# A change to a kernel

A Trainium2 kernel in raw Bass. Each change is traced through the code before it is run; then its result is given, and at the end why.

## The inputs

The reference program's inputs, by name, type and shape:

~~~text
x: float32 [1, 512, 1024]
ctx_2048: float32 [1, 8192, 1024]
mask_BxSxS2_ff0: float32 [1, 512, 8192]
L0_xattn_Wq: float32 [1024, 1024]
L0_xattn_bq: float32 [1024]
L0_xattn_Wk: float32 [1024, 1024]
L0_xattn_bk: float32 [1024]
L0_xattn_Wv: float32 [1024, 1024]
L0_xattn_bv: float32 [1024]
L0_attn_Wq: float32 [1024, 1024]
L0_attn_Wk: float32 [1024, 256]
L0_attn_Wv: float32 [1024, 256]
L0_attn_Wproj: float32 [1024, 1024]
L0_attn_q_gain: float32 [16]
L0_attn_q_A: float32 [1024, 16]
L0_attn_q_B: float32 [16, 1024]
L0_attn_k_A: float32 [1024, 16]
L0_attn_k_B: float32 [16, 256]
L0_attn_v_A: float32 [1024, 16]
L0_attn_v_B: float32 [16, 256]
L0_attn_p_A: float32 [1024, 16]
L0_attn_p_B: float32 [16, 1024]
L0_ffn_router_weight: float32 [16, 1024]
L0_ffn_e_bias: float32 [16]
L0_ffn_w_up: float32 [16, 1024, 512]
L0_ffn_w_down: float32 [16, 512, 1024]
L0_ffn_shared_up: float32 [1024, 2048]
L0_ffn_shared_down: float32 [2048, 1024]
~~~

## The kernel

This version passes the check below. Parts that the changes do not touch are left out, as marked.

~~~python
from contextlib import ExitStack
import numpy as np
import concourse.bass as bass
from concourse import mybir
F32 = mybir.dt.float32
F32R = mybir.dt.float32r
I32 = mybir.dt.int32
ALU = mybir.AluOpType
ACT = mybir.ActivationFunctionType
AX = mybir.AxisListType
P = 128
T = 512
D = 1024
TB = T // P
DB = D // P
W = 512
# ... lines 17 to 19 left out
def matmul_3pass(out, lhs_hi, lhs_lo, rhs_hi, rhs_lo, first, last):
    def emit(pe):
        pe.matmul(out, lhs_hi, rhs_hi, start=first, stop=False)
        pe.matmul(out, lhs_hi, rhs_lo, start=False, stop=False)
        return pe.matmul(out, lhs_lo, rhs_hi, start=False, stop=last)
    return emit
class Memory:
    def __init__(self, nc, stack):
        self.nc, self.stack = nc, stack
    def sb(self, name, shape, dt=F32, stack=None):
        return (stack or self.stack).enter_context(self.nc.sbuf_tensor(name, shape, dt))
    def psum(self, name, shape, dt=F32, stack=None):
        return (stack or self.stack).enter_context(self.nc.psum_tensor(name, shape, dt))
    def sem(self, name):
        return self.stack.enter_context(self.nc.semaphore(name))
# ... lines 35 to 39 left out
class LayerNorm:
# ... lines 41 to 46 left out
    def half_stats(self, dve, x, stats, tb, h):
        dve.bn_stats(stats[:, tb, h, :], x[:, tb, h * W:(h + 1) * W]).then_inc(self.bn_done, 1)
# ... lines 49 to 67 left out
def cross_projections(nc, m, ins, resid, QT, K, V, raw, at, kv_loaded, ident, ln):
# ... lines 69 to 79 left out
    xt_ready, xt_hi_done, xt_lo_done = m.sem("a_xt_ready"), m.sem("a_xt_hi"), m.sem("a_xt_lo")
# ... lines 81 to 83 left out
    with ExitStack() as stage:
        sb = lambda *a: m.sb(*a, stack=stage)
# ... lines 86 to 91 left out
        tmp = at("a_tmp", [P, 2, W], F32, "s_sb", 4096)
        bank = m.psum("a_banks", [P, 8, W], stack=stage)
        xT_hi = V_hi[:, 1, :, :].rearrange("p b n -> p (b n)").rearrange("p (e t) -> p e t", t=T)
        xT_lo = V_lo[:, 1, :, :].rearrange("p b n -> p (b n)").rearrange("p (e t) -> p e t", t=T)
        def w_buf(t, w):
            return t[:, 1, 4 * (w % 2):4 * (w % 2) + 4, :]
        def out_tile(o, hi):
# ... lines 99 to 103 left out
            return (V_hi if hi else V_lo)[:, 0, i, (g - 4) * W:(g - 3) * W]
        with nc.Block() as block:
# ... lines 106 to 127 left out
            def _(pe):
                pe.wait_ge(ident_done, 2)
                for n in range(2 * TB):
                    t, h = divmod(n, 2)
                    pe.wait_ge(ln.xn_done, t + 1)
                    if n >= 2:
                        pe.wait_ge(xt_lo_done, n - 1)
# ... lines 135 to 139 left out
                pe.wait_ge(xt_lo_done, 2 * TB)
                for w in range(HALVES):
                    g, h = divmod(w, 2)
                    pe.wait_ge(w_split, w + 1)
                    for i in range(4):
# ... lines 145 to 147 left out
                        for j in range(4):
                            e = 4 * h + j
                            if g < 4:
                                lhs = [w_buf(x, w)[:, j, i * P:(i + 1) * P] for x in (K_hi, K_lo)]
                                rhs = [xT_hi[:, e, :], xT_lo[:, e, :]]
                            else:
                                lhs = [x[:, e, i * P:(i + 1) * P] for x in (xT_hi, xT_lo)]
                                rhs = [w_buf(x, w)[:, j, :] for x in (K_hi, K_lo)]
                            mm = matmul_3pass(bank[:, 4 * (g % 2) + i, :], *lhs, *rhs,
                                              first=e == 0, last=e == DB - 1)(pe)
# ... lines 158 to 162 left out
            def _(act):
                def weights_hi(w):
# ... lines 165 to 170 left out
                    act.activation(w_buf(K_hi, w), raw[:, w % 2, :].rearrange("p (e n) -> p e n", n=W),
                                   ACT.Copy).then_inc(w_hi_done, 1)
                weights_hi(0)
                weights_hi(1)
                for n in range(2 * TB):
                    t, h = divmod(n, 2)
                    act.wait_ge(xt_ready, n + 1)
                    act.activation(xT_hi[:, 4 * h:4 * h + 4, t * P:(t + 1) * P],
                                   bank[:, 6 + n % 2, :].rearrange("p (e t) -> p e t", t=P),
                                   ACT.Copy).then_inc(xt_hi_done, 1)
                for g in range(GROUPS):
                    if 2 * g + 2 < HALVES:
                        weights_hi(2 * g + 2)
                    for o in range(4 * g, 4 * g + 4):
                        act.wait_ge(biased, o + 1)
                        act.activation(out_tile(o, True), tmp[:, o % 2, :], ACT.Copy).then_inc(out_hi, 1)
# ... lines 187 to 189 left out
            def _(dve):
                def weights_lo(w):
                    dve.wait_ge(w_hi_done, w + 1)
                    dve.tensor_tensor(w_buf(K_lo, w), raw[:, w % 2, :].rearrange("p (e n) -> p e n", n=W),
# ... lines 194 to 199 left out
                for n in range(2 * TB):
                    t, h = divmod(n, 2)
                    dve.wait_ge(xt_hi_done, n + 1)
                    dst = (slice(None), slice(4 * h, 4 * h + 4), slice(t * P, (t + 1) * P))
                    dve.tensor_tensor(xT_lo[dst], bank[:, 6 + n % 2, :].rearrange("p (e t) -> p e t", t=P),
                                      f32(xT_hi[dst]), ALU.subtract).then_inc(xt_lo_done, 1)
# ... lines 206 to 208 left out
                for g in range(GROUPS):
                    if 2 * g + 2 < HALVES:
                        weights_lo(2 * g + 2)
                    for o in range(4 * g, 4 * g + 4):
# ... lines 213 to 216 left out
                        psum = bank[:, 4 * (g % 2) + i, :]
                        if g < 2:
                            op = dve.tensor_scalar(tmp[:, o % 2, :], psum, b_cols[:, o:o + 1], SCALE,
                                                   ALU.add, ALU.mult)
                        elif g < 4:
                            op = dve.tensor_scalar(tmp[:, o % 2, :], psum, b_cols[:, o:o + 1], None, ALU.add)
                        else:
                            op = dve.tensor_tensor(tmp[:, o % 2, :], psum, bv_rows[:, (g - 4) * W:(g - 3) * W],
                                                   ALU.add)
                        op.then_inc(biased, 1)
                        dve.wait_ge(out_hi, o + 1)
                        dve.tensor_tensor(out_tile(o, False), tmp[:, o % 2, :], f32(out_tile(o, True)),
                                          ALU.subtract).then_inc(out_lo, 1)
                    if 2 * g + 3 < HALVES:
                        weights_lo(2 * g + 3)
H, HKV, HD = 16, 4, 64
GROUP = H // HKV
RANK = 16
RMS_EPS = float(np.finfo(np.float32).eps)
MASKED = -1e30
PAIRS = H // 2
UNITS = TB * PAIRS
PIECES = 3 * TB
CHUNKS = 16
STEPS = TB * CHUNKS
SPLITS = STEPS - TB
BODY = 2 * TB
Y_BANK, FILL_BANK = 4, 5
MINC = 2 * T // P
MAXC = (2 * T - 16) // P + 16
# ... lines 247 to 252 stand in the diff
    V_hi, V_lo = V
    PT_hi, PT_lo = PT
    names = """masked rowmax newmax stats_ready exp_done pt_ready pt_hi pt_lo pv_ready acc_done sum_done
        kv_hi kv_split recip zeros_done y_cleared scores_ready""".split()
    b = {n: m.sem("b_" + n) for n in names}
    mask_loaded = [m.sem(f"b_mask_loaded{i}") for i in range(4)]
    names = """tab_loaded consts_done causal_done ab_loaded p_loaded table_hi table_split
        xt_ready xt_hi xt_lo w_hi w_split group_done lr_ready lr_hi lr_lo
        out_ready piece_out ms_done rms_done gain_done gained normed cos_done sin_done
        rotated qk_ready qk_read v_step vss vnorm vn_done
        s_ready s_masked s_max s_exp pt_ready pt_act pt_dve y_ready recip_done y_done
        yv dot along y_out ab_ready ab_added add_done""".split()
    s = {n: m.sem("c_" + n) for n in names}
    with ExitStack() as stage:
        sb = lambda *a: m.sb(*a, stack=stage)
        neg_rowmax = sb("b_neg_rowmax", [P, 2])
        neg_max = sb("b_neg_max", [P, 2, TB])
        change = sb("b_change", [P, TB])
        alpha = sb("b_alpha", [P, TB])
        rowsum = sb("b_rowsum", [P, TB])
        total = sb("b_total", [P, TB])
        stats, mean_var = sb("c_stats", [P, TB, 2, 6]), sb("c_mean_var", [P, TB, 2])
        rstd, consts = sb("c_rstd", [P, TB]), sb("c_consts", [P, 3])
        cos, sin = sb("c_cos", [P, TB, HD // 2]), sb("c_sin", [P, TB, HD // 2])
        gain, causal = sb("c_gain", [P, H]), sb("c_causal", [P, P])
        stack_mask = sb("c_stack_mask", [P, 5])
        vss, ms = sb("c_vss", [P, TB * HKV]), sb("c_ms", [P, 3, 8])
        s_neg_max, s_rowsum, recip = sb("c_neg_max", [P, 2, 2]), sb("c_rowsum", [P, 2, 2]), sb("c_recip", [P, 4, 2])
        dots = sb("c_dots", [P, 2, GROUP])
        bank = m.psum("b_banks", [P, 8, W], stack=stage)
        S_ps, T_ps = bank[:, 0:2, :], bank[:, 2:4, :]
        zeros = at("c_zeros", [P, D], F32, "lr")
        lr_s, lr_lo = at("c_lr_s", [P, T], F32R, "lr"), at("c_lr_lo", [P, T], F32R, "lr", 2048)
        qT, y = at("c_qT", [P, PAIRS, T], F32, "QT_hi"), at("c_y", [P, TB, D], F32, "QT_lo")
        A_raw, A_hi, A_lo = (at("c_A_raw", [P, DB, P], F32, "QT_hi"), at("c_A_hi", [P, DB, P], F32R, "QT_hi", 4096),
                             at("c_A_lo", [P, DB, P], F32R, "QT_hi", 8192))
        B_raw = at("c_B_raw", [P, 3, W], F32, "QT_hi", 12288)
        B = at("c_B", [P, 3, 2, W], F32R, "QT_lo", 4096)
        B_m, B_s = B[:, :, 0, :], B[:, :, 1, :]
        p_s = at("c_p_s", [P, 2, D], F32R, "QT_lo", 4096)
        kT = at("c_kT", [P, HKV, T], F32, "V_hi1")
        lr_hi = at("c_lr_hi", [P, T], F32R, "V_hi1")
        v_sb, vn = at("c_v", [P, TB, HKV * HD], F32, "V_hi1", 8192), at("c_vn", [P, TB, HKV * HD], F32, "V_hi1", 12288)
        piece = at("c_piece", [P, 3, W], F32, "V_lo1")
        sq, cosp = at("c_sq", [P, 2, W], F32, "V_lo1", 6144), at("c_cosp", [P, 2, W], F32, "V_lo1", 10240)
        along = at("c_along", [P, 2, GROUP * HD], F32, "V_lo1", 14336)
        p_sb, pT_sb = at("c_probs", [P, 2, 2, W], F32, "s_sb"), at("c_PT", [P, 2, 2, W], F32, "PT")
        p_raw, p_hi = at("c_p_raw", [P, 2, D], F32, "s_sb"), at("c_p_hi", [P, 2, D], F32R, "PT")
        v_sq = at("c_v_sq", [P, TB * HKV * HD], F32, "PT")
        xT_hi, xT_lo = (x[:, 0, :, :].rearrange("p b n -> p (b n)").rearrange("p (e t) -> p e t", t=T)
                        for x in (V_hi, V_lo))
        blocks = lambda ap: ap.rearrange("p (e t) -> p e t", t=P)
        def O_ps(u):
            return bank[:, 4 + 2 * (u % 2):6 + 2 * (u % 2), :].rearrange("p h n -> p (h n)")
        def split_tile(hi, u):
            par, q = (u // TB + 1) % 2, u % TB
            k, v = (K_hi, V_hi) if hi else (K_lo, V_lo)
            if q < 2:
                return k[:, par, 4 * q:4 * q + 4, :]
            return v[:, par, 2 * (q - 2):2 * (q - 2) + 2, :]
        def raw_tile(u):
            n = W if u % TB < 2 else D
# ... lines 315 to 321 left out
        def w_raw(w):
            return raw[:, w % 2, :].rearrange("p (e n) -> p e n", n=W)
# ... lines 324 to 330 left out
        def xt_bank(n):
# ... lines 332 to 335 left out
            return bank[:, Y_BANK if n % 2 == 0 else FILL_BANK, :]
# ... lines 337 to 344 left out
        def turn_bank(j):
            return bank[:, j % 2 if j < 8 else Y_BANK, :]
# ... lines 347 to 363 left out
        def passes(engine, step, after):
# ... lines 365 to 369 left out
            last = STEPS - BODY
            for u in range(BODY):
                step(last, u, last + u)
            after(STEPS)
        with nc.Block() as block:
            @block.sync
            def _(sp):
# ... lines 377 to 403 left out
                for i in range(2):
                    sp.dma_start(F["s_raw"][:, i, :], ins["shared_w"][i]).then_inc(d[f"s_loaded{i}"], 16)
            @block.gpsimd
            def _(pool):
# ... lines 408 to 443 left out
                def quarter(q):
                    t, g = divmod(q, HKV)
                    rows = along[:, q % 2, :].rearrange("p (a d) -> p a d", d=HD)
# ... lines 447 to 452 left out
                    pool.tensor_tensor(rows, y[:, t, g * GROUP * HD:(g + 1) * GROUP * HD].rearrange(
                        "p (a d) -> p a d", d=HD), unit, ALU.mult).then_inc(s["yv"], 1)
                    pool.wait_ge(s["dot"], q + 1)
                    pool.tensor_tensor(rows, unit, dots[:, q % 2, :].unsqueeze(2).to_broadcast([P, GROUP, HD]),
# ... lines 457 to 475 left out
                def tables():
                    pool.wait_ge(s["out_ready"], PIECES)
                    pool.wait_ge(s["qk_ready"], PIECES)
                    for dst, src in ((F["rw"], ins["router_w"]), (F["tok_id"][:, :], ins["tok_id"]),
                                     (F["iota"], ins["iota"].to_broadcast([P, P])),
                                     (F["rank"][:, :], ins["rank"].to_broadcast([P, E])),
                                     (F["e_bias"][:, :], ins["e_bias"].to_broadcast([P, E]))):
                        pool.dma_start(dst, src).then_inc(d["tab_loaded"], 16)
                    pool.memset(F["ones"], 1.0).then_inc(d["consts_done"], 1)
                    pool.memset(F["zero16"][:, :], 0.0).then_inc(d["consts_done"], 1)
                    pool.wait_ge(d["consts_done"], 2)
                    pool.affine_select(out=F["below"], in_=F["ones"], compare_op=ALU.is_gt, fill=0.0,
                                       base=0, pattern=[[1, P]], channel_multiplier=-1).then_inc(d["consts_done"], 1)
                for q in range(3, 16):
# ... lines 490 to 494 left out
                    if q == 12:
                        ln.rstd(pool, 2, mean_var, rstd, consts, 1)
                        pool.wait_ge(s["xt_ready"], 2 * TB + 2 * 2 + 2)
                        pool.memset(f32(F["rw_pair"]), 0.0).then_inc(d["consts_done"], 1)
# ... lines 499 to 501 left out
            def _(pe):
                def scores(base, u, known):
# ... lines 504 to 508 left out
                    for f in range(DB):
                        mm = matmul_3pass(S_ps[:, u % 2, :],
                                          QT_hi[:, f, qb * P:(qb + 1) * P], QT_lo[:, f, qb * P:(qb + 1) * P],
                                          K_hi[:, par, f, :], K_lo[:, par, f, :],
                                          first=f == 0, last=f == DB - 1)(pe)
# ... lines 514 to 522 left out
                def values(base, u, known):
# ... lines 524 to 529 left out
                    for k in range(4):
                        for h in range(2):
                            mm = matmul_3pass(bank[:, 4 + 2 * (u % 2) + h, :],
                                              PT_hi[:, u % 2, k * P:(k + 1) * P],
                                              PT_lo[:, u % 2, k * P:(k + 1) * P],
                                              V_hi[:, par, k, h * W:(h + 1) * W],
                                              V_lo[:, par, k, h * W:(h + 1) * W],
                                              first=k == 0, last=k == 3)(pe)
# ... lines 538 to 564 left out
                def project(g, t, first, last, out):
                    rows = slice(t * P, (t + 1) * P)
                    for e in range(first, last):
                        pe.wait_ge(s["w_split"], 2 * g + e // 4 + 1)
                        mm = matmul_3pass(out, xT_hi[:, e, rows], xT_lo[:, e, rows],
# ... lines 570 to 572 left out
                def low_rank():
# ... lines 574 to 576 left out
                    for e in range(DB):
                        mm = matmul_3pass(bank[:, 6, :], A_hi[:, e, :], A_lo[:, e, :], xT_hi[:, e, :], xT_lo[:, e, :],
                                          e == 0, e == DB - 1)(pe)
                    mm.then_inc(s["lr_ready"], 1)
                def project_low(g, t):
                    out, rows = piece_bank(TB * g + t), slice(t * P, (t + 1) * P)
# ... lines 583 to 585 left out
                    mm = pe.matmul(out, lr_s[:, rows], B_s[:, g, :], start=False, stop=g == 0)
                    if g:
                        mm = pe.matmul(out, lr_lo[:, rows], B_m[:, g, :], start=False, stop=True)
# ... lines 589 to 635 left out
                def heads_scores(u):
# ... lines 637 to 647 left out
                    for h in range(2):
                        rows = slice(HD * h, HD * h + HD)
                        mm = pe.matmul(s_banks(u)[:, h, 0:n], qT[rows, p, qb * P:(qb + 1) * P],
                                       kT[rows, 2 * p // GROUP, 0:n], start=True, stop=True)
# ... lines 652 to 664 left out
                def heads_values(u):
# ... lines 666 to 672 left out
                    for h in range(2):
                        for k in range(keys):
                            mm = pe.matmul(bank[:, Y_BANK, h * HD:(h + 1) * HD],
# ... lines 676 to 678 left out
                def weights_low(i):
# ... lines 680 to 683 left out
                    pe.matmul(bank[:, Y_BANK, :], p_s[0:3 * RANK, 0, e * P:(e + 1) * P],
                              p_s[0:3 * RANK, 1, (w // 2 - 3) * W:(w // 2 - 2) * W],
# ... lines 686 to 729 left out
                def output(o, first, last):
                    t, c = divmod(o, 2)
                    if first == 0:
# ... lines 733 to 735 left out
                    mm = project(3 + c, t, first, last, out_bank(o))
                    if last == DB:
# ... lines 738 to 740 left out
                    if st < UNITS:
                        heads_scores(st)
                    if 1 <= st <= UNITS:
                        heads_transpose(st - 1)
                    if st >= 2:
                        heads_values(st - 2)
                    fill(st, 0)
                    slot(2 * st + 1)
                    fill(st, 1)
                def turn_xn(t):
                    pe.wait_ge(ln.xn_done, 2 * TB + t + 1)
                    for h in range(2):
                        n = 2 * t + h
                        if n >= 4:
                            pe.wait_ge(d["xt_lo_done"], n - 3)
                        for i in range(4):
                            e = 4 * h + i
                            mm = pe.transpose(xn_bank(n)[:, i * P:(i + 1) * P], F["xn"][:, t, e * P:(e + 1) * P],
                                              ident[:, :])
                        mm.then_inc(d["xt_ready"], 1)
                output(5, 4, DB)
                pe.wait_ge(s["y_done"], UNITS)
                turn_y(3)
                turn_xn(0)
                turn_xn(1)
# ... lines 766 to 771 stand in the diff
                act.wait_ge(b["zeros_done"], 1)
                act.dma_start(y_dram[MINC * P:, :].rearrange("(c p) d -> p c d", p=P),
                              zeros[:, :].unsqueeze(1).to_broadcast([P, MAXC - MINC, D])
                              ).then_inc(b["y_cleared"], 16)
                def pt_hi(base, u, known):
                    act.wait_ge(b["pt_ready"], base + (u + 1))
                    if known >= 2:
                        act.wait_ge(b["pv_ready"], base + (u - 1))
                    act.activation(PT_hi[:, u % 2, :], T_ps[:, u % 2, :], ACT.Copy).then_inc(b["pt_hi"], 1)
                def weights_hi(w):
                    raw_loaded(act, w % 2, w // 2 + (w >= 2))
                    if w < 4:
                        act.wait_ge(b["scores_ready"], STEPS if w >= 2 else SPLITS)
                    else:
                        act.wait_ge(s["group_done"], w // 2 - 1)
                    if w >= 6:
                        act.wait_ge(s["ab_added"], 4 * (w - 5))
                    act.activation(w_piece(K_hi, w), w_raw(w), ACT.Copy).then_inc(s["w_hi"], 1)
                def step(base, u, known):
                    qb = u % TB
                    if known >= 1:
                        pt_hi(base, u - 1, known - 1)
                    act.wait_ge(b["stats_ready"], base + (u + 1))
                    if known >= TB:
                        act.activation(alpha[:, qb:qb + 1], change[:, qb:qb + 1], ACT.Exp)
                    act.activation(s_sb[:, u % 4, :], s_sb[:, u % 4, :], ACT.Exp,
                                   bias=neg_max[:, (u // TB) % 2, qb:qb + 1],
                                   accum_out=rowsum[:, qb:qb + 1]).then_inc(b["exp_done"], 1)
                    if known < SPLITS:
# ... lines 801 to 803 left out
                        act.activation(split_tile(True, u), raw_tile(u), ACT.Copy).then_inc(b["kv_hi"], 1)
# ... lines 805 to 807 left out
                def xt_hi(n):
# ... lines 809 to 813 left out
                    act.activation(xt_tile(xT_hi, n), blocks(xt_bank(n)), ACT.Copy).then_inc(s["xt_hi"], 1)
                def take_piece(j):
# ... lines 816 to 824 left out
                    act.activation(piece[:, j % 3, 0:n], piece_bank(j)[:, 0:n], ACT.Copy)
                    if j < TB:
                        act.activation(v_sb[:, j, :], piece_bank(j)[:, n:2 * n], ACT.Copy)
                    for h in range(heads(j)):
                        cols = slice(h * HD, (h + 1) * HD)
# ... lines 830 to 832 left out
                def turned_piece(j):
# ... lines 834 to 837 left out
                    act.activation(dst, blocks(turn_bank(j)), ACT.Copy).then_inc(s["qk_read"], 1)
                def pt_act(u):
# ... lines 840 to 843 left out
                    act.activation(pT_sb[:, u % 2, 0, 0:n], bank[:, 0, 0:n], ACT.Copy).then_inc(s["pt_act"], 1)
# ... lines 845 to 861 left out
                act.activation(A_hi[:, :, :], A_raw[:, :, :], ACT.Copy).then_inc(s["table_hi"], 1)
                act.activation(B_m[:, :, :], B_raw[:, :, :], ACT.Copy).then_inc(s["table_hi"], 1)
# ... lines 864 to 868 left out
                act.activation(lr_hi[:, :], bank[:, 6, :], ACT.Copy).then_inc(s["lr_hi"], 1)
# ... lines 870 to 882 left out
                act.activation(p_hi[0:3 * RANK, :, :], p_raw[0:3 * RANK, :, :], ACT.Copy).then_inc(s["table_hi"], 1)
# ... lines 884 to 917 left out
                def xn_hi(n):
                    act.wait_ge(d["xt_ready"], n + 1)
                    act.activation(xt_tile(F["xT_hi"], n), blocks(xn_bank(n)), ACT.Copy).then_inc(d["xt_hi_done"], 1)
                def shared_hi(i):
                    act.wait_ge(d[f"s_loaded{i}"], 16)
                    act.wait_ge(s["out_ready"], PIECES + 2 * TB - 1)
                    act.activation(F["s_hi"][:, i, :], F["s_raw"][:, i, :], ACT.Copy).then_inc(d["s_hi"], 1)
# ... lines 925 to 930 left out
                act.activation(F["rw_pair"][:, :, 0:E], F["rw"], ACT.Copy).then_inc(d["rw_hi_done"], 1)
# ... lines 932 to 939 left out
            def _(dve):
# ... lines 941 to 1025 left out
                def xt_lo(n):
                    dve.wait_ge(s["xt_hi"], n + 1)
                    dve.tensor_tensor(xt_tile(xT_lo, n), blocks(xt_bank(n)), f32(xt_tile(xT_hi, n)),
                                      ALU.subtract).then_inc(s["xt_lo"], 1)
                def turn_by_cos(j):
# ... lines 1031 to 1033 left out
                    if j >= TB:
                        first = 8 * (j // TB - 1)
                        dve.tensor_tensor(scale, scale, gain[:, first:first + 8], ALU.mult).then_inc(s["gained"], 1)
# ... lines 1037 to 1092 left out
                def take_y(u):
# ... lines 1094 to 1098 left out
                    dve.tensor_tensor(y[:, qb, p * P:(p + 1) * P].rearrange("p (h d) -> p h d", d=HD),
                                      bank[:, Y_BANK, 0:P].rearrange("p (h d) -> p h d", d=HD),
# ... lines 1101 to 1106 left out
                def take_along(q):
                    t, g = divmod(q, HKV)
                    cols = slice(g * GROUP * HD, (g + 1) * GROUP * HD)
# ... lines 1110 to 1112 left out
                def weights_add(i):
# ... lines 1114 to 1116 left out
                    block = raw[:, w % 2, (i % 4) * W:(i % 4 + 1) * W]
                    dve.wait_ge(s["ab_ready"], i + 1)
                    dve.tensor_tensor(block, block, bank[:, Y_BANK, :], ALU.add).then_inc(s["ab_added"], 1)
                def add_out(o):
                    t, c = divmod(o, 2)
                    dve.wait_ge(s["out_ready"], PIECES + o + 1)
                    dve.tensor_tensor(resid[:, t, c * W:(c + 1) * W], resid[:, t, c * W:(c + 1) * W],
# ... lines 1124 to 1129 left out
                def third_norm(t):
                    if t == 0:
                        dve.wait_ge(s["w_split"], 10)
                    ln.norm(dve, 2, resid, F["xn"], mean_var, rstd, t)
                def xn_lo(n):
                    dve.wait_ge(d["xt_hi_done"], n + 1)
                    dve.tensor_tensor(xt_tile(F["xT_lo"], n), blocks(xn_bank(n)), f32(xt_tile(F["xT_hi"], n)),
                                      ALU.subtract).then_inc(d["xt_lo_done"], 1)
                def shared_lo(i):
                    dve.wait_ge(d["s_hi"], i + 1)
                    dve.tensor_tensor(F["s_lo"][:, i, :], F["s_raw"][:, i, :], f32(F["s_hi"][:, i, :]),
# ... lines 1141 to 1248 left out
                dve.tensor_tensor(F["rw_pair"][:, :, 2 * E:3 * E], F["rw"], f32(F["rw_pair"][:, :, 0:E]),
                                  ALU.subtract).then_inc(d["rw_split"], 1)
# ... lines 1251 to 1262 left out
F = 2048
# ... lines 1264 to 1282 left out
def ffn_semaphores(m):
    names = """s_loaded0 s_loaded1 s_hi s_split s_split_pool unit_ready unit_relu unit_square unit_hi unit_lo unit_added
        tab_loaded consts_done xt_ready xt_hi_done xt_lo_done rw_hi_done rw_split logits_ready lg_read
# ... lines 1286 to 1290 left out
def ffn_tiles(m, at, stage):
    F = {"xT_hi": at("d_xT_hi", [P, DB, T], F32R, "QT_hi"), "xT_lo": at("d_xT_lo", [P, DB, T], F32R, "s_sb"),
         "aT_hi": at("d_aT_hi", [P, 4, T], F32R, "V_hi"), "aT_lo": at("d_aT_lo", [P, 4, T], F32R, "V_hi", 8192),
# ... lines 1294 to 1299 left out
         "a_e": at("e_a", [P, W], F32, "V_lo1", 8192), "r_e": at("e_relu", [P, W], F32, "V_lo1", 10240),
         "r_u": at("d_relu", [P, W], F32, "V_lo1", 12288), "a_u": at("d_square", [P, W], F32, "V_lo1", 14336),
# ... lines 1302 to 1306 left out
         "rank": m.sb("d_rank", [P, E], stack=stage), "tok_id": m.sb("d_tok_id", [P, TB], stack=stage),
         "e_bias": m.sb("d_e_bias", [P, E], stack=stage), "zero16": m.sb("d_zero16", [P, E], stack=stage)}
    F["xn"] = F["e_raw"]
    F["rw_pair"] = F["e_hi"][:, 2, :].rearrange("p (e n) -> p e n", n=P)
    F["rw"] = F["xg"][:, T:T + DB * E].rearrange("p (e n) -> p e n", n=E)
    F["ones"], F["below"], F["iota"] = (F["a_e"][:, i * P:(i + 1) * P] for i in range(3))
    return F
def ffn(nc, m, ins, resid, ident, xn_dram, y_dram, ln, out, s, F):
    rows_loaded = [m.sem(f"d_rows{t}") for t in range(TB)]
    with ExitStack() as stage:
        sb = lambda *a: m.sb(*a, stack=stage)
        xT_hi, xT_lo, aT_hi, aT_lo = F["xT_hi"], F["xT_lo"], F["aT_hi"], F["aT_lo"]
        s_hi, s_lo, s_raw = F["s_hi"], F["s_lo"], F["s_raw"]
        e_hi, e_lo, e_raw = F["e_hi"], F["e_lo"], F["e_raw"]
        r_u, a_u, r_e, a_e = F["r_u"], F["a_u"], F["r_e"], F["a_e"]
        xg, y_sb = F["xg"], F["y_sb"]
        idx = sb("e_idx", [P, 1], I32)
        xgT_hi, xgT_lo, eaT_hi, eaT_lo = F["xgT_hi"], F["xgT_lo"], F["eaT_hi"], F["eaT_lo"]
        rank, tok_id, e_bias, zero16 = F["rank"], F["tok_id"], F["e_bias"], F["zero16"]
        slots_i, weights = sb("slots_i", [P, TOPK, TB], I32), sb("weights", [P, TOPK, TB])
        tokens_i, meta = sb("tokens_i", [P, NC, 1], I32), sb("meta", [P, NC + 2, 1], I32)
        small = lambda n: sb(n, [P, TB, EG])
        gmax, gscore, gleft, gkey, gpick, gmask = (small("d_gmax"), small("d_gscore"), small("d_gleft"),
                                                   small("d_gkey"), small("d_gpick"), small("d_gmask"))
        lg_lo = sb("d_lg_lo", [P, TB, E])
        top, wsum = sb("d_top", [P, TB]), sb("d_wsum", [P, TB])
        chunks, chunk_end = sb("d_chunks", [P, E]), sb("d_chunk_end", [P, E])
        first_slot = sb("d_first_slot", [P, E])
        kt = lambda n: sb(n, [P, TOPK, TB])
        pos, slot, chunk, lane = kt("d_pos"), kt("d_slot"), kt("d_chunk"), kt("d_lane")
        is_chunk = sb("d_is_chunk", [P, TOPK * TB, NC])
        expert = sb("d_expert", [P, NC])
        xn, rw_pair, ones, below, iota = F["xn"], F["rw_pair"], F["ones"], F["below"], F["iota"]
        score, biased, left, key, mask, pick0, pick1 = (
            r_e[:, i * TB * E:(i + 1) * TB * E].rearrange("p (t e) -> p t e", e=E) for i in range(7))
        pick = [pick0, pick1]
        lT = xg[:, 0:T]
        ended = xg[:, T + DB * E:T + DB * E + NC * E].rearrange("p (c e) -> p c e", e=E)
# ... lines 1345 to 1351 stand in the diff
        tok_ps = bank[:, 6, 256:256 + NC]
        blocks = lambda ap: ap.rearrange("p (e t) -> p e t", t=P)
        wide = lambda ap: ap.rearrange("p (e n) -> p e n", n=W)
        def shared_place(i):
            if 4 <= i < 12:
                return e_hi[:, i - 4, :], e_lo[:, i - 4, :]
            if i >= 28:
                return e_hi[:, i - 28, :], e_lo[:, i - 28, :]
            return s_hi[:, i % SHARED_RING, :], s_lo[:, i % SHARED_RING, :]
        def shared_piece_free(eng, i, before_last=None):
            if i == 6:
                eng.wait_ge(s["logits_ready"], 1)
            elif 12 <= i < 16:
                eng.wait_ge(s["unit_ready"], i - 11)
            elif 16 <= i < 20:
                eng.wait_ge(s["unit_ready"], 24)
            elif 20 <= i < 24:
                eng.wait_ge(s["unit_ready"], 24 + i - 19)
            elif 24 <= i < 28:
                eng.wait_ge(s["unit_ready"], 36)
            elif i >= 28:
                eng.wait_ge(s["e_used"], before_last * 8 + 12)
        def shared_split(eng, i):
            if 4 <= i < 8:
                eng.wait_ge(s["s_split_pool"], i - 3)
# ... lines 1377 to 1392 left out
        with nc.Block() as block:
            @block.sync
            def _(sp):
# ... lines 1396 to 1422 left out
                last = last_chunk(sp)
# ... lines 1424 to 1456 left out
                with sp.Fori(STATIC, last - 1) as c:
                    load_chunk_up(c + 2, c * 8 + 12)
                    load_chunk_down(c + 1, c * 8 + 16)
                load_chunk_down(last, last * 8 + 4)
# ... lines 1461 to 1463 left out
            def _(pool):
# ... lines 1465 to 1510 left out
                last = last_chunk(pool)
                with pool.Fori(STATIC, last - 1) as c:
# ... lines 1513 to 1515 left out
                square(last)
                for n in range(37, 40):
                    unit_square(n)
                pool.wait_ge(s["gathered"], (last + 2) * 16)
                pool.wait_ge(s["y_stored"], (last + 1) * 16)
                pool.sem_inc(s["idx_seen"], 1)
                for i in range(TOPK * TB):
# ... lines 1523 to 1525 left out
                    pool.indirect_dma_start(rows[i], None, y_dram,
# ... lines 1527 to 1529 left out
            def _(pe):
                def unit(n):
# ... lines 1532 to 1534 left out
                    if i < UP_UNITS:
# ... lines 1536 to 1538 left out
                        for e in range(DB):
                            mm = matmul_3pass(dst, w_hi[:, e, :], w_lo[:, e, :], xT_hi[:, e, :], xT_lo[:, e, :],
                                              e == 0, e == DB - 1)(pe)
                    else:
# ... lines 1543 to 1545 left out
                        for f in range(4):
                            w_hi, w_lo = (x[:, c * W:(c + 1) * W] for x in shared_place(8 * g + 4 + f))
# ... lines 1548 to 1550 left out
                def turn_rows(c, half):
# ... lines 1552 to 1555 left out
                    for i in range(4):
                        e = 4 * half + i
                        mm = pe.transpose(bank[:, X_BANK + half, i * P:(i + 1) * P], xg[:, e * P:(e + 1) * P],
                                          ident[:, :])
                    mm.then_inc(s["tx_ready"], 1)
                def up(c, k, first):
# ... lines 1562 to 1564 left out
                    for j in range(4):
                        pe.wait_ge(s["e_split"], k + j + 1)
                        for i in range(2):
                            e, cols = 2 * j + i, slice(i * W, (i + 1) * W)
                            mm = matmul_3pass(bank[:, H_BANK, :], xgT_hi[:, e, :], xgT_lo[:, e, :],
                                              e_hi[:, first + j, cols], e_lo[:, first + j, cols],
                                              e == 0, e == DB - 1)(pe)
                        mm.then_inc(s["e_used"], 1)
                def turn_a(c):
                    pe.wait_ge(s["a_done"], c + 1)
                    if not isinstance(c, int) or c >= 1:
                        pe.wait_ge(s["ta_lo"], c)
                    for f in range(4):
                        mm = pe.transpose(bank[:, A_BANK, f * P:(f + 1) * P], a_e[:, f * P:(f + 1) * P], ident[:, :])
                    mm.then_inc(s["ta_ready"], 1)
                def down(c, k, first):
                    pe.wait_ge(s["ta_lo"], c + 1)
                    if not isinstance(c, int) or c >= 1:
                        pe.wait_ge(s["y_done"], c)
                    for f in range(4):
                        pe.wait_ge(s["e_split"], k + f + 1)
                        for h in range(2):
                            cols = slice(h * W, (h + 1) * W)
                            mm = matmul_3pass(bank[:, Y_BANK + h, :], eaT_hi[:, f, :], eaT_lo[:, f, :],
                                              e_hi[:, first + f, cols], e_lo[:, first + f, cols], f == 0, f == 3)(pe)
                        mm.then_inc(s["e_used"], 1)
                def chunk_step(c, up_k, down_k, turn_next):
                    up(c + 1, up_k, 4)
                    turn_a(c)
                    if turn_next:
# ... lines 1595 to 1605 stand in the diff
                    mm = pe.transpose(lgt[:, t, :], lT[:, t * P:(t + 1) * P], ident[:, :])
                mm.then_inc(s["logits_ready"], 1)
                for n in range(1, 4):
                    unit(n)
                pe.wait_ge(s["mask_done"], 1)
                pe.wait_ge(s["consts_done"], 3)
                for t in range(TB):
                    for b in range(t):
                        pe.matmul(before[:, t, :], ones, mask[:, b, :], start=b == 0, stop=False)
                    pe.matmul(before[:, t, :], below, mask[:, t, :], start=t == 0, stop=True)
                for b in range(TB):
                    mm = pe.matmul(count, ones, mask[:, b, :], start=b == 0, stop=b == TB - 1)
                mm.then_inc(s["pos_ready"], 1)
                for n in range(4, 10):
                    unit(n)
                pe.wait_ge(s["ab_done"], 1)
                for i in range(TOPK * TB):
                    mm = pe.matmul(tok_ps, is_lane[:, i, :], is_chunk[:, i, :], start=i == 0,
                                   stop=i == TOPK * TB - 1)
                mm.then_inc(s["tok_ready"], 1)
                for n in range(10, 13):
                    unit(n)
                turn_rows(0, 0)
                turn_rows(0, 1)
                for n in range(13, 16):
# ... lines 1631 to 1668 left out
                last = last_chunk(pe)
                with pe.Fori(STATIC, last - 1) as c:
# ... lines 1671 to 1678 left out
                turn_a(last)
                unit(39)
                down(last, last * 8 + 4, 4)
# ... lines 1682 to 1684 left out
            def _(act):
                def shared_hi(i, before_last=None):
                    act.wait_ge(s[f"s_loaded{i % 2}"], 16 * (i // 2 + 1))
                    shared_piece_free(act, i, before_last)
                    act.activation(shared_place(i)[0], s_raw[:, i % 2, :], ACT.Copy).then_inc(s["s_hi"], 1)
# ... lines 1690 to 1701 left out
                def expert_hi(k, turn, j, first):
                    act.wait_ge(s[f"e_loaded{j}"], turn * 16)
                    if not isinstance(k, int) or k >= EXPERT_RING:
                        act.wait_ge(s["e_used"], k - EXPERT_RING + 1)
                    else:
                        act.wait_ge(s["unit_ready"], UNITS_A_GROUP + (k - 3 if k >= 4 else 0))
                    act.activation(e_hi[:, first + j, :], e_raw[:, j, :], ACT.Copy).then_inc(s["e_hi"], 1)
                def rows_hi(c):
                    for h in range(2):
                        act.wait_ge(s["tx_ready"], c * 2 + h + 1)
                        act.activation(xgT_hi[:, 4 * h:4 * h + 4, :], blocks(bank[:, X_BANK + h, :]),
                                       ACT.Copy).then_inc(s["tx_hi"], 1)
                def relu(c, k_end):
                    act.wait_ge(s["e_used"], k_end)
                    if not isinstance(c, int) or c >= 1:
                        act.wait_ge(s["a_done"], c)
                    act.activation(r_e[:, :], bank[:, H_BANK, :], ACT.Relu).then_inc(s["relu_done"], 1)
                def a_hi(c):
                    act.wait_ge(s["ta_ready"], c + 1)
                    act.activation(eaT_hi[:, :, :], blocks(bank[:, A_BANK, :]), ACT.Copy).then_inc(s["ta_hi"], 1)
                def y(c, k_end):
                    act.wait_ge(s["e_used"], k_end)
                    if not isinstance(c, int) or c >= 1:
                        act.wait_ge(s["y_stored"], c * 16)
                    act.activation(wide(y_sb[:, :]), bank[:, Y_BANK:Y_BANK + 2, :], ACT.Copy).then_inc(s["y_done"], 1)
                    act.wait_ge(s["y_done"], c + 1)
# ... lines 1728 to 1734 stand in the diff
                act.activation(lg_lo[:, :, :], lgt[:, :, 2 * E:3 * E], ACT.Copy).then_inc(s["lg_read"], 1)
                act.wait_ge(s["scored"], 1)
                act.activation(score, score, ACT.Exp, scale=-1.0).then_inc(s["exp_done"], 1)
                shared_hi(4)
                for n in range(1, 4):
                    unit(n)
                    shared_hi(4 + n)
                for i in range(8, 12):
                    shared_hi(i)
                for j in range(4):
                    expert_hi(j, 1, j, 0)
                unit(12)
                rows_hi(0)
                shared_hi(12)
                shared_hi(13)
                unit(13)
                shared_hi(14)
                unit(14)
                shared_hi(15)
                unit(15)
                for j in range(2):
                    expert_hi(4 + j, 2, j, 4)
                relu(0, 4)
                rows_hi(1)
                for j in range(2, 4):
# ... lines 1760 to 1791 left out
                last = last_chunk(act)
                with act.Fori(STATIC, last - 1) as c:
# ... lines 1794 to 1804 left out
                relu(last, prev * 8 + 8)
# ... lines 1806 to 1813 left out
                a_hi(last)
# ... lines 1815 to 1818 left out
                y(last, last * 8 + 8)
# ... lines 1820 to 1822 left out
                for c in range(2):
                    act.wait_ge(s["unit_added"], 31 + c)
                    act.wait_ge(s["add_done"], TB)
                    act.dma_start(out[TB - 1][:, c * W:(c + 1) * W],
                                  resid[:, TB - 1, c * W:(c + 1) * W]).then_inc(s["out_stored"], 16)
                act.wait_ge(s["out_stored"], 16 * (TB + 1))
            @block.vector
            def _(dve):
# ... lines 1831 to 1845 left out
                def add_unit(n):
# ... lines 1847 to 1850 left out
                    dst = resid[:, t, c * W:(c + 1) * W]
                    dve.tensor_tensor(dst, dst, unit_bank(n), ALU.add).then_inc(s["unit_added"], 1)
                def expert_lo(k, j, first):
                    dve.wait_ge(s["e_hi"], k + 1)
                    dve.tensor_tensor(e_lo[:, first + j, :], e_raw[:, j, :], f32(e_hi[:, first + j, :]),
                                      ALU.subtract).then_inc(s["e_split"], 1)
                def rows_lo(c):
                    for h in range(2):
                        dve.wait_ge(s["tx_hi"], c * 2 + h + 1)
                        part = slice(4 * h, 4 * h + 4)
                        dve.tensor_tensor(xgT_lo[:, part, :], blocks(bank[:, X_BANK + h, :]),
                                          f32(xgT_hi[:, part, :]), ALU.subtract).then_inc(s["tx_lo"], 1)
                def a_lo(c):
                    dve.wait_ge(s["ta_hi"], c + 1)
                    dve.tensor_tensor(eaT_lo[:, :, :], blocks(bank[:, A_BANK, :]), f32(eaT_hi[:, :, :]),
# ... lines 1866 to 1880 left out
                def route_scores():
                    dve.wait_ge(s["lg_read"], 2)
# ... lines 1883 to 1917 left out
                def route_chunks():
                    dve.wait_ge(s["pos_ready"], 1)
                    step(dve.tensor_scalar(chunks[:, :], count, 0.5, None, ALU.is_gt))
                    for n in range(1, T // P):
# ... lines 1922 to 1933 left out
                def route_slots():
# ... lines 1935 to 1943 left out
                    for n in range(1, T // P):
# ... lines 1945 to 2036 left out
                last = last_chunk(dve)
                with dve.Fori(STATIC, last - 1) as c:
# ... lines 2039 to 2047 left out
                for j in range(4):
                    expert_lo(last * 8 + (4 + j), j, 4)
# ... lines 2050 to 2053 left out
                a_lo(last)
# ... lines 2055 to 2058 left out
                def add_rows(t):
                    dve.wait_ge(rows_loaded[t], 16 * TOPK)
                    for k in range(TOPK):
# ... lines 2062 to 2066 left out
                        op = dve.scalar_tensor_tensor(resid[:, t, :], rows[i], weights[:, k, t:t + 1],
# ... lines 2068 to 2080 left out
                    add_unit(n)
def build(nc, ins, out):
    xn_dram = nc.dram_tensor("xn_dram", (T, D), F32, kind="Internal").ap()
    y_dram = nc.dram_tensor("y_dram", (MAXC * P, D), F32, kind="Internal").ap()
    with ExitStack() as stack:
        m = Memory(nc, stack)
        resid = m.sb("resid", [P, TB, D])
        ident = m.sb("ident", [P, P])
        ln = LayerNorm(m)
        with ExitStack() as stage:
            sizes = {"QT_hi": 16384, "QT_lo": 16384, "K_hi": 32768, "V_hi": 32768, "K_lo": 32768, "V_lo": 32768,
                     "raw": 16384, "s_sb": 8192, "PT": 8192, "lr": 4096}
            arena = m.sb("arena", [P, sum(sizes.values()) // 4], stack=stage)
            starts, end = {}, nc.sbuf_base - sum(sizes.values())
            for n, size in sizes.items():
                starts[n], end = end, end + size
            starts["V_hi1"], starts["V_lo1"] = starts["V_hi"] + 16384, starts["V_lo"] + 16384
            def at(name, shape, dt, region, extra=0):
                return nc.alloc_sbuf_tensor_at(name, shape, dt, offset=starts[region] + extra)
            QT = [at(n, [P, DB, T], F32R, n) for n in ("QT_hi", "QT_lo")]
            K = [at(n, [P, 2, DB, W], F32R, n) for n in ("K_hi", "K_lo")]
            V = [at(n, [P, 2, 4, D], F32R, n) for n in ("V_hi", "V_lo")]
            raw = at("raw", [P, 2, 2048], F32, "raw")
            s_sb = at("b_scores", [P, 4, W], F32, "s_sb")
            PT = [at(n, [P, 2, W], F32R, "PT", i * 4096) for i, n in enumerate(("b_PT_hi", "b_PT_lo"))]
            kv_loaded = [m.sem(f"kv_loaded{i}") for i in range(2)]
            cross_projections(nc, m, ins, resid, QT, K, V, raw, at, kv_loaded, ident, ln)
            d, F = ffn_semaphores(m), ffn_tiles(m, at, stage)
            attention(nc, m, ins, resid, QT, K, V, raw, s_sb, PT, at, kv_loaded, ident, y_dram, ln, d, F)
            ffn(nc, m, ins, resid, ident, xn_dram, y_dram, ln, out, d, F)
def lay_out(a):
    f = np.float32
    c = np.ascontiguousarray
    col = lambda v: v.reshape(DB, P).T
    pieces = lambda w, cols: w.reshape(-1, 4, P, cols, W).transpose(3, 0, 2, 1, 4).reshape(-1, P, 4 * W)
    x, ctx = a["x"][0], a["ctx_2048"][0]
    past = ctx[:ctx.shape[0] - T]
    k = past.reshape(-1, T, 2, 4, P).transpose(0, 2, 4, 3, 1).reshape(-1, 2, P, 4 * W)
    v = past.reshape(-1, 2, 2, P, D).transpose(0, 1, 3, 2, 4).reshape(-1, 2, P, 2 * D)
    mask = a["mask_BxSxS2_ff0"][0].reshape(TB, P, -1, W).transpose(2, 0, 1, 3)
    att = lambda n: a["L0_attn_" + n]
    ffn = lambda n: a["L0_ffn_" + n]
    A, B, low_p = np.zeros((D, P), f), np.zeros((P, 3 * W), f), np.zeros((3 * RANK, 2, D), f)
    for i in range(3):
        A[:, 32 * i:32 * i + 16], A[:, 32 * i + 16:32 * i + 32] = att("k_A"), att("v_A")
        B[32 * i:32 * i + 16, 0:256], B[32 * i + 16:32 * i + 32, 256:512] = att("k_B"), att("v_B")
        low_p[16 * i:16 * i + 16, 0], low_p[16 * i:16 * i + 16, 1] = att("p_A").T, att("p_B")
    A[:, 96:112], A[:, 112:128] = att("q_A"), att("q_A")
    B[96:112, 512:], B[112:128, 512:] = att("q_B"), att("q_B")
    low = np.zeros((P, 5), f)
    low[64:96, 0] = low[32:64, 1] = low[112:128, 1] = low[16:32, 2] = low[32:48, 3] = -1.0
    low[96:112, 4] = 1.0
    up = ffn("shared_up").reshape(DB, P, 4, 4, P).transpose(2, 3, 1, 0, 4).reshape(4, 4, P, D)
    down = ffn("shared_down").reshape(4, 4, P, D)
    inv_freq = f(1.0) / f(10000.0) ** (np.arange(0, HD, 2, dtype=f) / f(HD))
    angle = (np.arange(T, dtype=f)[:, None] * inv_freq[None, :]).astype(np.float64)
    table = lambda t: c(t.astype(f).reshape(TB, P, HD // 2).transpose(1, 0, 2))
    return {
        "x": c(x.reshape(TB, P, D)),
        "xattn_w": c(np.concatenate([pieces(a["L0_xattn_W" + n].T, 2) for n in "qkv"])),
# ... lines 2141 to 2143 left out
        "mask": c(np.concatenate([mask[-1:], mask[:-1]]).reshape(-1, P, W)),
        "attn_w": c(pieces(np.concatenate([att("Wk"), att("Wv"), att("Wq"), att("Wproj")], 1), 5)),
        "attn_A": c(A.reshape(DB, P, P).transpose(1, 0, 2)),
        "attn_B": c(B.reshape(P, 3, W)),
# ... lines 2148 to 2153 left out
        "router_w": c(ffn("router_weight").T.reshape(DB, P, E).transpose(1, 0, 2)),
# ... lines 2155 to 2157 left out
        "tok_id": c(np.arange(T, dtype=f).reshape(TB, P).T),
# ... lines 2159 to 2161 left out
def kernel(**inputs):
# ... lines 2163 to 2171 left out
    return result.reshape(1, T, D)
~~~

## The check

Each version is built for the chip and then run in the instruction-level simulator with its race detector on. The run must end, and the outputs must be finite and agree with the reference within bounds. A version can fail by a data race, a semaphore race, a deadlock, NaN or inf, wrong values, a read of memory that it has not written, or a refusal by the build. The simulator fills memory that was never written with NaN and refuses most reads of bytes that still belong to an earlier tile.

## Change 1, to the kernel above

~~~diff
--- before.py
+++ after.py
@@ -247,6 +247,12 @@
 AB_SLOTS = (0, 1, 2, 3, 4, 5, 6, 8, 10, 11, 12, 13, 14, 15, 16, 17)
 PIECE_SLOTS = {8: 7, 9: 18, 10: 20, 11: 28}
 ROWS_SLOTS = {0: 24, 1: 40, 2: 56}
+def route_rows(pe, out, F, first, last):
+    for e in range(DB):
+        w, rows = F["rw_pair"][:, e, :], slice(first, last)
+        pe.matmul(out[:, rows], w, F["xT_hi"][:, e, rows], start=e == 0, stop=False)
+        mm = pe.matmul(out[:, rows], w, F["xT_lo"][:, e, rows], start=False, stop=e == DB - 1)
+    return mm
 def attention(nc, m, ins, resid, QT, K, V, raw, s_sb, PT, at, kv_loaded, ident, y_dram, ln, d, F):
     QT_hi, QT_lo = QT
     K_hi, K_lo = K
@@ -766,6 +772,9 @@
                 output(6, 0, DB)
                 turn_xn(2)
                 output(7, 0, DB)
+                pe.wait_ge(d["xt_lo_done"], 6)
+                pe.wait_ge(d["rw_split"], 1)
+                route_rows(pe, bank[:, Y_BANK, :], F, 0, 3 * P)
                 turn_xn(3)
             @block.scalar
             def _(act):
@@ -1345,7 +1354,7 @@
         is_lane = y_sb[:, :].rearrange("p (i n) -> p i n", n=P)
         rows = [e_raw[:, i, :] for i in range(4)] + [s_raw[:, i, :] for i in range(2)] + [xg[:, :], y_sb[:, :]]
         bank = m.psum("d_banks", [P, 8, W], stack=stage)
-        H_BANK, A_BANK, X_BANK, Y_BANK = 2, 3, 4, 6
+        H_BANK, A_BANK, X_BANK, Y_BANK, LOGIT_BANK = 2, 3, 4, 6, 4
         lgt = bank[:, 7, :].rearrange("p (t n) -> p t n", n=P)
         before = bank[:, 6, 0:TB * E].rearrange("p (t e) -> p t e", e=E)
         count = bank[:, 6, 128:144]
@@ -1595,11 +1604,7 @@
                         turn_rows(c + 2, 0)
                         turn_rows(c + 2, 1)
                 pe.wait_ge(s["xt_lo_done"], 2 * TB)
-                pe.wait_ge(s["rw_split"], 1)
-                for e in range(DB):
-                    pe.matmul(bank[:, 6, :], rw_pair[:, e, :], xT_hi[:, e, :], start=e == 0, stop=False)
-                    mm = pe.matmul(bank[:, 6, :], rw_pair[:, e, :], xT_lo[:, e, :], start=False, stop=e == DB - 1)
-                mm.then_inc(s["logits_ready"], 1)
+                route_rows(pe, bank[:, LOGIT_BANK, :], F, 3 * P, T).then_inc(s["logits_ready"], 1)
                 unit(0)
                 pe.wait_ge(s["lg_read"], 1)
                 for t in range(TB):
@@ -1728,7 +1733,7 @@
                     act.dma_start(y_dram.rearrange("(c p) d -> c p d", p=P)[c], y_sb[:, :]).then_inc(s["y_stored"], 16)
                 shared_hi(2)
                 act.wait_ge(s["logits_ready"], 1)
-                act.activation(lT, bank[:, 6, :], ACT.Copy).then_inc(s["lg_read"], 1)
+                act.activation(lT, bank[:, LOGIT_BANK, :], ACT.Copy).then_inc(s["lg_read"], 1)
                 shared_hi(3)
                 unit(0)
                 act.wait_ge(s["logits_ready"], 2)
~~~

### Trace

1. The diff, hunk by hunk.
 - A new `route_rows(pe, out, F, first, last)` issues 16 matmuls (8 values of e, hi and lo) over columns `first:last`, with `start` on e = 0 hi and `stop` on e = 7 lo.
 - The PE end of `attention` gains waits for `xt_lo_done` 6 and `rw_split` 1, then `route_rows` into `bank[:, Y_BANK, :]`, columns 0:384, before `turn_xn(3)`. There `bank` is `b_banks` and `Y_BANK` is 4.
 - `ffn` gains `LOGIT_BANK = 4`.
 - The PE start of `ffn` loses the `rw_split` wait and the full-width loop. It writes only columns 384:512 of `d_banks` bank 4 and increments `logits_ready`.
 - ACT's copy to `lT` moves from bank 6 to bank 4, still 512 columns wide.

2. Operand shapes. `rw_pair[:, e, :]` is [128, 128], since `e_hi[:, 2, :]` is viewed with n=P. `xT_hi[:, e, 0:384]` is [128, 384] F32R, and the output is 384 fp32 columns, 1536 bytes in one bank. The second part is [128, 128] into columns 384:512. Both fit the 2 KiB bank, and no start offset breaks element alignment. These forms are legal.

3. Does the second group's `start` destroy the first group's sums? The first group ends with `stop=e == DB - 1`. The second starts at column 384 in the same bank and quadrants. The Trainium skill's PSUM page says that `first_mm` clears bits over the bank but leaves data in columns it does not write. The first group never accumulates again, so its sums survive in physical PSUM. In the second group, e = 0 hi overwrites and the other 15 matmuls add.

4. Are the inputs of the early group ready? `xt_lo_done` reaches 6 after `xn_lo(0)` to `xn_lo(5)`, which cover token blocks 0, 1 and 2, both halves of e: columns 0:384. Each `xn_lo(n)` waits for `xt_hi_done` n+1, so the hi tiles are covered as well. `xn_hi(6)` and `xn_hi(7)` write columns 384:512 and do not overlap. `rw_split` is incremented by the subtract that writes `rw_pair[:, :, 2 * E:3 * E]` and reads the hi part. Its predecessors on the hi side are partly in lines 925 to 930, left out. The increment itself is the same one the old `ffn` loop relied on.

5. Can the new waits close a cycle? `turn_xn(2)` issues transposes n = 4, 5 before the wait for 6, so that count needs no later PE work. `turn_xn(3)` supplies n = 6 and 7. A cycle would need ACT or DVE to reach `xn_hi(6)` or `xn_lo(6)` before the router-weight split. The calls of `xn_hi` and `xn_lo` lie in left-out lines around 931 and 1249, so this order is not shown. `third_norm(3)` needs `output(6)` and `output(7)`, both issued ahead of the new waits. No cycle is visible in print.

6. Is bank 4 free when `route_rows` starts? `take_y` reads it, and PE waits for `y_done` UNITS before `turn_y(3)`. The last line of `xt_bank` names bank 4 for even n, so `turn_y(3)` may write it; `xt_lo` then reads it. `output(6, 0, DB)` consumes the t = 3 rows, but its waits (lines 733 to 735) are left out. Those tiles must be split before the projection is right, and the projection precedes the new write. `out_bank` and `xn_bank` are also left out, so whether `turn_xn(3)` uses bank 4 is not shown. The reuse test `n >= 4` with count n-3 fits a ring of four places.

7. After the stage change, what touches bank 4 before ACT reads it? The first PE matmuls of `ffn` in print are the second `route_rows`. `unit(0)` goes to `unit_bank`, whose definition is left out. `turn_rows(0, 0)` writes `X_BANK` = 4, but much later: PE passes `wait_ge(s["lg_read"], 1)` first, and ACT increments that on the `lT` copy. The new clash between LOGIT_BANK and X_BANK is closed by this wait.

8. Is the removed `rw_split` wait still effective? PE met it in `attention`, and the semaphore comes from `ffn_semaphores(m)`, which outlives both stages. The `xt_lo_done` wait for 8 remains. `logits_ready` still counts 1 after the second group. TensorE completes matmuls in order, so that increment also follows the earlier group. ACT's wait therefore orders the data.

9. Under which name are the bytes read? The first 384 columns are written through `b_banks`, from `bank = m.psum("b_banks", [P, 8, W], stack=stage)` in `attention`. That stage is left when `attention` returns. `ffn` then makes `bank = m.psum("d_banks", [P, 8, W], stack=stage)`, a new tensor over all 8 banks, so the addresses coincide. Within `d_banks`, bank 4 receives only columns 384:512 before ACT runs `act.activation(lT, bank[:, LOGIT_BANK, :], ACT.Copy)`. That read takes columns 0:512.

10. Does any line write 0:384 under `d_banks` first? The PE group is `route_rows(pe, bank[:, LOGIT_BANK, :], F, 3 * P, T)`, and inside it `rows = slice(first, last)` restricts every output. The other visible writer, `turn_rows`, comes after the copy. Three quarters of the copied row, 1536 of 2048 bytes per partition, thus still belong to `b_banks`. The check states that most reads of such bytes are refused. The SBUF values that cross the stages do so under one name: `F` is built once by `ffn_tiles` and handed to both functions, as is `resid`. PSUM has no such shared handle.

11. Weighing. Hardware values would be right by steps 3 and 8, and no race is visible. The ownership fault of steps 9 and 10 occurs on every schedule, at the first `lT` copy. The hidden ACT/DVE order of step 5 could stop the run earlier, but nothing printed shows it. The forecast is a refused read of bytes of the earlier PSUM tensor. The main doubt is whether a raw PSUM tensor released and reallocated at the same address counts as a different tile; if it does not, the version should pass.

Verdict before the run: it reads memory that it has not written, or goes out of bounds (chance of passing: 36 in 100).

### Result

The version read memory that it had not written, or went out of bounds.

~~~text
RuntimeError: Attempt to read data for psum tensor d_banks (id: 3) accessed memory that's potentially conflicting with
  - b_banks (line 32, 
~~~

## Trying a fix

Steps 9 and 10 found this: the cut message names `d_banks` as the tensor read and `b_banks`, allocated at line 32, as the conflicting owner, which fits columns 0:384 of the `lT` copy. A repair needs one PSUM tensor living through both functions; `F` already crosses them.

~~~diff
--- before.py
+++ after.py
@@ -286,5 +286,5 @@
         s_neg_max, s_rowsum, recip = sb("c_neg_max", [P, 2, 2]), sb("c_rowsum", [P, 2, 2]), sb("c_recip", [P, 4, 2])
         dots = sb("c_dots", [P, 2, GROUP])
-        bank = m.psum("b_banks", [P, 8, W], stack=stage)
+        bank = F["banks"]
         S_ps, T_ps = bank[:, 0:2, :], bank[:, 2:4, :]
         zeros = at("c_zeros", [P, D], F32, "lr")
@@ -1317,4 +1317,5 @@
          "e_bias": m.sb("d_e_bias", [P, E], stack=stage), "zero16": m.sb("d_zero16", [P, E], stack=stage)}
     F["xn"] = F["e_raw"]
+    F["banks"] = m.psum("b_banks", [P, 8, W], stack=stage)
     F["rw_pair"] = F["e_hi"][:, 2, :].rearrange("p (e n) -> p e n", n=P)
     F["rw"] = F["xg"][:, T:T + DB * E].rearrange("p (e n) -> p e n", n=E)
@@ -1354,5 +1355,5 @@
         is_lane = y_sb[:, :].rearrange("p (i n) -> p i n", n=P)
         rows = [e_raw[:, i, :] for i in range(4)] + [s_raw[:, i, :] for i in range(2)] + [xg[:, :], y_sb[:, :]]
-        bank = m.psum("d_banks", [P, 8, W], stack=stage)
+        bank = F["banks"]
         H_BANK, A_BANK, X_BANK, Y_BANK, LOGIT_BANK = 2, 3, 4, 6, 4
         lgt = bank[:, 7, :].rearrange("p (t n) -> p t n", n=P)
~~~

Both route groups and the `lT` copy now name one tensor, so no byte changes owner. It is allocated after `cross_projections` releases `a_banks`, so the eight banks still fit, and `build` holds it until `ffn` returns. The second `start` leaves columns 0:384 as data. The remaining risk is a left-out `xn_bank`, `out_bank` or `unit_bank` that touches bank 4, which could now show as a race or wrong values. A pass is likely. Chance of passing: 84 in 100.

The patched version passed the check.

The run confirms the forecast: the refused read is gone and no race or wrong value shows; the patched version was not run on a chip. The patch removes the ownership conflict by extending one tensor's life. Matmuls, waits and bank addresses stay as they were, and no order is added. It gives up only the release of PSUM between the two functions. On a chip the patched program would thus do the same as the refused one; the patch satisfies the check's ownership rule and mends no fault that the printed lines show for a chip. The try said that a repair needs one PSUM tensor through both functions, which is too strict: copying columns 0:384 to SBUF through `b_banks` inside `attention` would also keep that read under the tensor that was written (not tried).

## Why change 1 failed

The deciding rule is the check's own: most reads of bytes that still belong to an earlier tile are refused. Before the change, `ffn` wrote all 512 columns of the logits bank under its own tensor before ACT copied them, so nothing in that bank had to outlive the stage of `attention`. The message quotes no instruction; that the `lT` copy is the refused read is likely, since it is the only PSUM read in print that the change moves.

On a chip (not run) the printed lines show no harm. Each tensor takes 8 × 512 × 4 = 16384 bytes per partition, all of PSUM, so the addresses must coincide. The Trainium skill's PSUM page says that `first_mm` clears bits and not data, and that matmuls complete in order, so `logits_ready` covers both groups.

The trace in hindsight. The forecast was right, and steps 9 and 10, which decided it, hold. The result settles the doubt in step 11: a PSUM tensor reallocated at the same address does count as a different one. Steps 4, 5, 6 and 7 touched left-out lines (the order of `xn_hi` and `xn_lo` calls, the waits of `output`, the bodies of `out_bank`, `xn_bank` and `unit_bank`) and said so; the patched version, with the same matmuls and waits, shows no deadlock or race there in the simulator.

To carry over. When a change moves part of a PSUM result into an earlier stage, check that the later read goes through the tensor that was written: a new tensor over the same banks does not inherit those columns in this check.
